# Two-layer eight-head graph attention with residuals and normalisation over sixteen graphs

A Trainium2 kernel in raw Bass, and a series of changes to it. Each change is traced through the code, then its result is given.

The kernel walks 32 units, one per graph and layer, in phases. Each phase attends over unit `u`, prepares unit `u + 1` (mask, transposes, projection, scores, exponentials) and ends unit `u - 1` (residual, normalisation, store). Inside a phase, eight heads of eight iterations run on the four compute queues, beside the DMAs of the sync queue, and each of the four works from slot tables such as `TURN_AT` and `APPLY`. PSUM holds four accumulators `acc`, the row scores `s_ps`, the projection `wide` and a shared bank `misc`; `y`, `y_parts`, `neg`, `pos` and `sums` pass each head between engines. Ordering between engines comes from counting semaphores, whose thresholds are computed from the unit, head and tile numbers.

## The inputs

The reference program's inputs, by name, type and shape:

~~~text
x: float32 [16, 1024, 512]
adj: int32 [16, 1024, 1024]
L0_gnn_W_proj: float32 [512, 512]
L0_gnn_W_att: float32 [8, 128]
L0_gnn_b_att: float32 [8]
L1_gnn_W: float32 [8, 512, 64]
L1_gnn_a1: float32 [8, 64]
L1_gnn_a2: float32 [8, 64]
~~~

## The kernel

This version passes the check below.

~~~python
import numpy as np
import concourse.bass as bass
from concourse import mybir
from contextlib import ExitStack
fp32 = mybir.dt.float32
bf16 = mybir.dt.bfloat16
fp8 = mybir.dt.float8e4
int32 = mybir.dt.int32
ALU = mybir.AluOpType
ACT = mybir.ActivationFunctionType
AX = mybir.AxisListType
P = 128
B, N, D = 16, 1024, 512
H, K = 8, 64
T = N // P
F = D // P
KD = K + 1
PARTS = 3
W3 = PARTS * KD
UNITS = 2 * B
SLOPE = 0.2
EPS = 1e-5
EDGE = 2.0 ** -6
SIGN_TO_EDGE = 4
CHUNK = 2
NCHUNK = T // CHUNK
PAIR = 2
PAIRS = T // PAIR
ACCS = 4
assert H * K == D
def gat_two_layers(nc, x, adj, W0, att0, b0, W1, a1, a2, ident_in, select_in, out):
    ctx = ExitStack()
    with ctx:
        def sb(name, shape, dt):
            return ctx.enter_context(nc.sbuf_tensor(name, shape, dt))
        def pb(name, shape, dt):
            return ctx.enter_context(nc.psum_tensor(name, shape, dt))
        def sem(name):
            return ctx.enter_context(nc.semaphore(name))
        ident = sb("ident", [P, P], fp32)
        ident_b = sb("ident_b", [P, P], bf16)
        ones = sb("ones", [P, P], fp32)
        select = sb("select", [P, H, P], bf16)
        weight = [sb(f"weight{l}", [P, F, D], fp32) for l in range(2)]
        score_w = [sb(f"score_w{l}", [P, F, 2 * H], fp32) for l in range(2)]
        score_b = sb("score_b", [P, 2, 2 * H], fp32)
        half_neg = sb("half_neg", [P, PAIR], fp32)
        xs = [sb(f"xs{p}", [P, T, D], fp32) for p in range(2)]
        mask = [sb(f"mask{p}", [P, T, N], fp8) for p in range(2)]
        adj_rows = sb("adj_rows", [P, 2, N], bf16)
        xT = sb("xT", [P, 2, F, P], fp32)
        h_ones = [sb(f"h_ones{q}", [P, T, H, KD], fp32) for q in range(2)]
        sd = [sb(f"sd{q}", [P, T, 2 * H], fp32) for q in range(2)]
        sT = [sb(f"sT{q}", [P, N], bf16) for q in range(2)]
        s_parts = sb("s_parts", [P, T, P], bf16)
        s_rest = sb("s_rest", [P, T, H], fp32)
        d_max = sb("d_max", [P, P], fp32)
        d_maxT = sb("d_maxT", [P, 1], fp32)
        d_diag = sb("d_diag", [P, H], fp32)
        d_top = sb("d_top", [P, H], fp32)
        zt = sb("zt", [P, T, H], fp32)
        args = sb("args", [P, 4, T, H], fp32)
        uvpq = [sb(f"uvpq{q}", [P, 4, T, H], fp32) for q in range(2)]
        h_sum = sb("h_sum", [P, D], fp32)
        h_mean = [sb(f"h_mean{q}", [P, H, K], fp32) for q in range(2)]
        neg = [sb(f"neg{k}", [P, T, N], fp8) for k in range(2)]
        pos = [sb(f"pos{k}", [P, T, N], fp8) for k in range(2)]
        y = sb("y", [P, 2, T, KD], fp32)
        y_parts = [sb(f"y_parts{k}", [P, 2, T, PARTS, KD], bf16) for k in range(2)]
        sums = [sb(f"sums{k}", [P, T, 2, KD], fp32) for k in range(2)]
        den = [sb(f"den{k}", [P, 3, T], fp32) for k in range(2)]
        o = sb("o", [P, T, D], fp32)
        stats = sb("stats", [P, T, 6], fp32)
        mv = sb("mv", [P, T, 2], fp32)
        rstd = sb("rstd", [P, T], fp32)
        shift = sb("shift", [P, T], fp32)
        staged = sb("staged", [P, 2, 2, D], fp32)
        s_ps = pb("s_ps", [P, N], fp32)
        acc = [pb(f"acc{k}", [P, 512], fp32) for k in range(ACCS)]
        misc = pb("misc", [P, 512], fp32)
        misc_b = misc[:, :].bitcast(bf16).rearrange("p (t n) -> p t n", t=T)
        wide = pb("wide", [P, 512], fp32)
        const_in = sem("const_in")
        w_in = sem("w_in")
        att_in = sem("att_in")
        x_in = [[sem(f"x_in{p}{k}") for k in range(PAIRS)] for p in range(2)]
        adj_in = [sem(f"adj_in{k}") for k in range(2)]
        out_stored = [sem(f"out_stored{k}") for k in range(2)]
        setup_dve = sem("setup_dve")
        setup_pool = sem("setup_pool")
        passed = sem("passed")
        s_rows = sem("s_rows")
        attended = sem("attended")
        xT_ps = sem("xT_ps")
        h_ps = sem("h_ps")
        sd_ps = sem("sd_ps")
        mask_ps = sem("mask_ps")
        guard_ps = sem("guard_ps")
        sT_ps = sem("sT_ps")
        mean_ps = sem("mean_ps")
        signed = sem("signed")
        xT_copied = sem("xT_copied")
        h_copied = sem("h_copied")
        exps = sem("exps")
        mean_copied = sem("mean_copied")
        rounded = sem("rounded")
        applied = sem("applied")
        acc_read = sem("acc_read")
        neg_made = sem("neg_made")
        edges = sem("edges")
        rest = sem("rest")
        sd_copied = sem("sd_copied")
        mask_copied = sem("mask_copied")
        guard = sem("guard")
        sT_made = sem("sT_made")
        sT_copied = sem("sT_copied")
        dens = sem("dens")
        residual = sem("residual")
        normed = sem("normed")
        scaled = sem("scaled")
        rest_v = sem("rest_v")
        combined = sem("combined")
        summed = sem("summed")
        rstds = sem("rstds")
        GUARD = 6
        def wait(eng, s, value):
            if not isinstance(value, int) or value > 0:
                eng.wait_ge(s, value)
        def stand_apart(eng):
            eng.sem_inc(passed, 1)
        def phases(eng, phase):
            phase(-1, 3)
            phase(0, 0)
            loops = B // 2 - 1
            with eng.Fori(0, loops) as i:
                for phi in (1, 2, 3):
                    phase(i, phi)
                phase(i + 1, 0)
            for phi in (1, 2, 3):
                phase(loops, phi)
            phase(loops + 1, 0)
        def parts_of(pair, phi):
            if not isinstance(pair, int):
                return True, True, True
            u = 4 * pair + phi
            return 0 <= u < UNITS, u + 1 < UNITS, u - 1 >= 0
        def next_phase(pair, phi):
            return (pair, phi + 1) if phi < 3 else (pair + 1, 0)
        def prev_phase(pair, phi):
            return (pair, phi - 1) if phi > 0 else (pair - 1, 3)
        def graph_of(pair, phi):
            return 2 * pair + phi % 2
        def mask_graph(pair, phi):
            return graph_of(*next_phase(pair, phi)) if phi in (0, 3) else None
        MASK_AT = [(0, 3), (2, 2), (3, 2), (3, 7), (4, 3), (4, 7), (5, 5), (6, 7)]
        TURN_AT = [(2, 5), (3, 0), (3, 3), (3, 6), (4, 1), (4, 4), (5, 0), (5, 3)]
        PROJECT_AT = [(2, 7), (3, 2), (3, 5), (3, 7), (4, 3), (4, 6), (5, 2), (5, 5)]
        def job(places, h, it):
            return places.index((h, it)) if (h, it) in places else None
        def heads_ahead(pair, phi, h):
            attn, prep, _ = parts_of(pair, phi)
            if h < H - 1:
                return (pair, phi, h + 1) if attn else None
            return (*next_phase(pair, phi), 0) if prep else None
        def head_behind(pair, phi, h):
            attn, _, ends = parts_of(pair, phi)
            if h > 0:
                return (pair, phi, h - 1) if attn else None
            return (*prev_phase(pair, phi), H - 1) if ends else None
        def unit(pair, phi):
            return 4 * pair + phi
        block = ctx.enter_context(nc.Block())
        @block.sync
        def _(sp):
            sp.dma_start(ident[:, :], ident_in).then_inc(const_in, 16)
            sp.dma_start(select[:, :, :].bitcast(mybir.dt.uint16), select_in).then_inc(const_in, 16)
            sp.dma_start(weight[0][:, :, :], W0.rearrange("(k p) o -> p k o", p=P)).then_inc(w_in, 16)
            for k in range(F):
                sp.dma_start(weight[1][:, k, :].rearrange("p (h o) -> p h o", h=H),
                             W1[:, k * P:(k + 1) * P, :].rearrange("h p o -> p h o")).then_inc(w_in, 16)
            for n, v in enumerate((att0[:, 0:K], att0[:, K:2 * K], a1, a2)):
                sp.dma_start(o[:, n, :].rearrange("p (h o) -> p h o", h=H),
                             v.rearrange("(a h) o -> a h o", a=1).to_broadcast([P, H, K])).then_inc(att_in, 16)
            sp.dma_start(score_b[:, 0, 0:H], b0.rearrange("(a h) -> a h", a=1).to_broadcast([P, H]))\
              .then_inc(att_in, 16)
            def load_x(g, p, k):
                tiles = slice(k * PAIR, (k + 1) * PAIR)
                src = x[bass.ds(g, 1)].rearrange("a (t p) d -> p (a t) d", p=P)
                sp.dma_start(xs[p][:, tiles, :], src[:, tiles, :]).then_inc(x_in[p][k], 16)
            for k in range(PAIRS):
                load_x(0, 0, k)
            def phase(pair, phi):
                attn, prep, ends = parts_of(pair, phi)
                done = T * unit(*prev_phase(pair, phi))
                g = graph_of(*prev_phase(pair, phi))
                final = ends and phi in (0, 3)
                for k in range(PAIRS):
                    if final:
                        wait(sp, applied, done + 2 * (k + 1))
                        dst = out[bass.ds(g, 1)].rearrange("a (t p) d -> p (a t) d", p=P)
                        sp.dma_start(dst[:, 2 * k:2 * k + 2, :], staged[:, k % 2, :, :])\
                          .then_inc(out_stored[k % 2], 16)
                    if prep and attn and phi in (0, 3):
                        load_x(mask_graph(pair, phi), (phi + 1) % 2, k)
            phases(sp, phase)
            for k in range(2):
                sp.wait_ge(out_stored[k], 16 * (2 * B + 1))
        @block.gpsimd
        def _(pool):
            def load_adj(g, it):
                src = adj[bass.ds(g, 1)].rearrange("a (t p) j -> p (a t) j", p=P)
                pool.dma_start(adj_rows[:, it % 2, :], src[:, it, :]).then_inc(adj_in[it % 2], 16)
            nc.gpsimd.memset(half_neg[:, :], -0.5).then_inc(setup_pool, 1)
            nc.gpsimd.memset(h_ones[0][:, :, :, K:KD], 1.0).then_inc(setup_pool, 1)
            nc.gpsimd.memset(h_ones[1][:, :, :, K:KD], 1.0).then_inc(setup_pool, 1)
            pool.wait_ge(setup_pool, 3)
            load_adj(0, 0)
            load_adj(0, 1)
            def scale_head(pair, phi, h):
                u, q = unit(pair, phi), phi % 2
                g = H * u + h
                if h == 0:
                    pool.wait_ge(exps, u + 1)
                    pool.wait_ge(h_copied, T * (u + 1))
                for k in range(2):
                    wait(pool, rest, 3 * g - 1 + k)
                    factor = uvpq[q][:, 2 + k, :, h:h + 1].to_broadcast([P, T, KD])
                    nc.gpsimd.tensor_tensor(y[:, k], h_ones[q][:, :, h, :], factor, ALU.mult).then_inc(scaled, 1)
            def rest_of_v(pair, phi, h):
                g = H * unit(pair, phi) + h
                pool.wait_ge(rounded, 4 * g + 1)
                nc.gpsimd.tensor_tensor(y[:, 0], y[:, 0], y_parts[h % 2][:, 0, :, 0, :], ALU.subtract)\
                  .then_inc(rest_v, 1)
            def combine_sums(pair, phi, h):
                u, q = unit(pair, phi), phi % 2
                g = H * u + h
                s = sums[h % 2]
                pool.wait_ge(acc_read, T * (g + 1))
                for k in range(2):
                    factor = uvpq[q][:, k, :, h:h + 1].to_broadcast([P, T, KD])
                    nc.gpsimd.tensor_tensor(s[:, :, k, :], s[:, :, k, :], factor, ALU.mult).then_inc(combined, 1)
                pool.wait_ge(combined, 6 * g + 2)
                nc.gpsimd.tensor_tensor(s[:, :, 0, :], s[:, :, 0, :], s[:, :, 1, :], ALU.add).then_inc(combined, 1)
            def divide_sums(pair, phi, h):
                u, q = unit(pair, phi), phi % 2
                g = H * u + h
                s, r = sums[h % 2], den[h % 2]
                o_h, fill = o[:, :, h * K:(h + 1) * K], s[:, :, 1, 0:K]
                pool.wait_ge(dens, 3 * g + 3)
                if h == 0:
                    wait(pool, residual, T * u)
                    pool.wait_ge(mean_copied, u + 1)
                nc.gpsimd.tensor_tensor(fill, r[:, 0:1, :].rearrange("p a t -> p t a").to_broadcast([P, T, K]),
                                        h_mean[q][:, h:h + 1, :].to_broadcast([P, T, K]), ALU.mult)\
                  .then_inc(combined, 1)
                nc.gpsimd.tensor_tensor(o_h, s[:, :, 0, 0:K],
                                        r[:, 2:3, :].rearrange("p a t -> p t a").to_broadcast([P, T, K]), ALU.mult)\
                  .then_inc(combined, 1)
                pool.wait_ge(combined, 6 * g + 5)
                nc.gpsimd.tensor_tensor(o_h, o_h, fill, ALU.add).then_inc(combined, 1)
            def rstd_pair(pair, phi, k):
                n = PAIRS * unit(pair, phi) + k
                tiles = slice(k * PAIR, (k + 1) * PAIR)
                pool.wait_ge(normed, 2 * PAIR * (n + 1))
                stand_apart(pool)
                nc.gpsimd.tensor_scalar(rstd[:, tiles], mv[:, tiles, 1], EPS, None, ALU.add).then_inc(rstds, 1)
                nc.gpsimd.tensor_scalar(shift[:, tiles], mv[:, tiles, 0], -1.0, None, ALU.mult).then_inc(rstds, 1)
                pool.wait_ge(rstds, 4 * n + 1)
                nc.gpsimd.tensor_tensor(rstd[:, tiles], rstd[:, tiles], half_neg[:, :], ALU.pow).then_inc(rstds, 1)
                pool.wait_ge(rstds, 4 * n + 3)
                nc.gpsimd.tensor_tensor(shift[:, tiles], shift[:, tiles], rstd[:, tiles], ALU.mult).then_inc(rstds, 1)
            def sum_tile(pair, phi, t):
                u, q = unit(pair, phi), phi % 2
                if t == 0:
                    return
                pool.wait_ge(h_copied, T * u + t + 1)
                if t == 1:
                    wait(pool, mean_ps, u)
                else:
                    pool.wait_ge(summed, (T - 1) * u + t - 1)
                first = h_ones[q][:, 0, :, 0:K] if t == 1 else h_sum[:, :].rearrange("p (h o) -> p h o", h=H)
                nc.gpsimd.tensor_tensor(h_sum[:, :].rearrange("p (h o) -> p h o", h=H), first,
                                        h_ones[q][:, t, :, 0:K], ALU.add).then_inc(summed, 1)
            def phase(pair, phi):
                attn, prep, ends = parts_of(pair, phi)
                if phi == 1 and not (isinstance(pair, int) and pair == B // 2 - 1):
                    pool.wait_ge(mask_ps, T * (2 * pair + 2))
                    for it in range(2):
                        load_adj(2 * pair + 2, it)
                for h in range(H):
                    ahead, behind = heads_ahead(pair, phi, h), head_behind(pair, phi, h)
                    norm = prev_phase(pair, phi) if ends and h in (2, 3) else None
                    if ahead:
                        scale_head(*ahead)
                    if norm and h == 2:
                        rstd_pair(*norm, 0)
                    if behind:
                        combine_sums(*behind)
                    if ahead:
                        rest_of_v(*ahead)
                    if norm and h == 3:
                        rstd_pair(*norm, 2)
                    if behind:
                        divide_sums(*behind)
                    if norm:
                        rstd_pair(*norm, 1 if h == 2 else 3)
                    for it in range(T):
                        if prep and job(PROJECT_AT, h, it) is not None:
                            sum_tile(*next_phase(pair, phi), job(PROJECT_AT, h, it))
                        t = job(MASK_AT, h, it)
                        if prep and phi in (0, 3) and t is not None and (t < T - 2 or phi == 3):
                            g = mask_graph(pair, phi)
                            pool.wait_ge(mask_ps, T * g + t + 1)
                            load_adj(g if t < T - 2 else g + 1, (t + 2) % T)
            phases(pool, phase)
        @block.scalar
        def _(act):
            def sign_tile(pair, phi, h, t):
                u, q = unit(pair, phi), phi % 2
                g = H * u + h
                if t == 0:
                    act.wait_ge(s_rows, g + 1)
                    act.wait_ge(sd_copied, T * (u + 1))
                    wait(act, attended, T * (g - 1))
                    stand_apart(act)
                nc.scalar.activation(neg[h % 2][:, t, :], s_ps[:, :], ACT.Sign,
                                     bias=sd[q][:, t, H + h:H + h + 1], saturate=False).then_inc(signed, 1)
            def round_part(pair, phi, h, part, k):
                g = H * unit(pair, phi) + h
                if part == 0:
                    act.wait_ge(scaled, 2 * g + k + 1)
                elif k == 0:
                    act.wait_ge(rest_v, g + 1)
                else:
                    act.wait_ge(rest, 3 * g + 1)
                nc.scalar.activation(y_parts[h % 2][:, k, :, part, :], y[:, k], ACT.Copy).then_inc(rounded, 1)
            def copy_xT(pair, phi, t):
                n = T * unit(pair, phi) + t
                act.wait_ge(xT_ps, n + 1)
                wait(act, sd_ps, n - 1)
                nc.scalar.activation(xT[:, t % 2], misc[:, :].rearrange("p (k n) -> p k n", k=F), ACT.Copy)\
                  .then_inc(xT_copied, 1)
            def copy_h(pair, phi, t):
                act.wait_ge(h_ps, T * unit(pair, phi) + t + 1)
                nc.scalar.activation(h_ones[phi % 2][:, t, :, 0:K], wide[:, :].rearrange("p (h o) -> p h o", h=H),
                                     ACT.Copy).then_inc(h_copied, 1)
            def apply_tile(pair, phi, t):
                u, p = unit(pair, phi), phi % 2
                k = t // PAIR
                dst = xs[p][:, t, :] if phi < 2 else staged[:, k % 2, t % PAIR, :]
                if t % PAIR == 0:
                    act.wait_ge(rstds, 4 * (PAIRS * u + k + 1))
                if phi >= 2 and t % PAIR == 0:
                    act.wait_ge(out_stored[k % 2], 16 * (2 * graph_of(pair, phi) + k // 2 + 1))
                nc.scalar.activation(dst, xs[p][:, t, :], ACT.Identity, bias=shift[:, t:t + 1], scale=rstd[:, t:t + 1])\
                  .then_inc(applied, 1)
            SIGNS = {0: (0, 1), 1: (2,), 2: (3,), 3: (4,), 4: (5,), 5: (6,), 6: (7,)}
            ROUND = {1: (0, 0), 2: (0, 1), 4: (1, 0), 5: (1, 1)}
            APPLY = {(2, 3): 0, (3, 0): 1, (3, 5): 2, (4, 0): 3}
            def phase(pair, phi):
                _, prep, ends = parts_of(pair, phi)
                nxt = next_phase(pair, phi)
                for h in range(H):
                    ahead = heads_ahead(pair, phi, h)
                    for it in range(T):
                        if h == 6 and it == 5 and prep:
                            act.wait_ge(guard, GUARD * (unit(*nxt) + 1))
                            nc.scalar.activation(uvpq[nxt[1] % 2][:, :, :, :], args[:, :, :, :], ACT.Exp)\
                              .then_inc(exps, 1)
                        if ahead:
                            for t in SIGNS.get(it, ()):
                                sign_tile(*ahead, t)
                            if it in ROUND:
                                round_part(*ahead, *ROUND[it])
                        if ends and (h, it) in APPLY:
                            for k in range(PAIR):
                                apply_tile(*prev_phase(pair, phi), PAIR * APPLY[h, it] + k)
                        if prep and job(TURN_AT, h, it) is not None:
                            copy_xT(*nxt, job(TURN_AT, h, it))
                        if prep and job(PROJECT_AT, h, it) is not None:
                            copy_h(*nxt, job(PROJECT_AT, h, it))
                    if h == 7 and prep:
                        act.wait_ge(mean_ps, unit(*nxt) + 1)
                        nc.scalar.activation(h_mean[nxt[1] % 2][:, :, :],
                                             wide[:, :].rearrange("p (h o) -> p h o", h=H), ACT.Copy,
                                             scale=1.0 / N).then_inc(mean_copied, 1)
            act.wait_ge(setup_pool, 3)
            phases(act, phase)
        @block.vector
        def _(dve):
            chain = [0]
            def link(ins):
                chain[0] += 1
                ins.then_inc(setup_dve, 1)
                dve.wait_ge(setup_dve, chain[0])
            nc.vector.memset(ones[:, :], 1.0)
            for k in range(2):
                nc.vector.memset(staged[:, k, :, :], 0.0).then_inc(out_stored[k], 16)
            nc.vector.memset(d_max[:, :], 0.0)
            nc.vector.memset(s_parts[:, :, :], 0.0)
            link(nc.vector.memset(score_b[:, 1, :], 0.0))
            link(nc.vector.memset(score_b[:, 0, H:2 * H], 0.0))
            dve.wait_ge(const_in, 32)
            link(nc.vector.tensor_copy(ident_b[:, :], ident[:, :]))
            dve.wait_ge(w_in, 16 * (1 + F))
            dve.wait_ge(att_in, 16 * 5)
            for l in range(2):
                for n in range(2):
                    vec = o[:, 2 * l + n, :].rearrange("p (a c) -> p a c", a=1).to_broadcast([P, F, D])
                    tmp = o[:, 4:4 + F, :]
                    link(nc.vector.tensor_tensor(tmp, weight[l][:, :, :], vec, ALU.mult))
                    link(nc.vector.tensor_reduce(score_w[l][:, :, n * H:(n + 1) * H],
                                                 tmp.rearrange("p k (h o) -> p k h o", h=H), AX.X, ALU.add))
            def read_acc(pair, phi, h, it):
                g = H * unit(pair, phi) + h
                dve.wait_ge(attended, T * g + it + 1)
                if it == 0:
                    wait(dve, combined, 6 * (g - 1))
                nc.vector.tensor_reduce(sums[h % 2][:, it],
                                        acc[it % ACCS][:, 0:2 * W3].rearrange("p (k s c) -> p k c s", k=2, s=PARTS),
                                        AX.X, ALU.add).then_inc(acc_read, 1)
            def make_edges(pair, phi, h, c):
                g = H * unit(pair, phi) + h
                tiles = slice(c * CHUNK, (c + 1) * CHUNK)
                n32, p32, m32 = (b[:, tiles, :].bitcast(int32) for b in (neg[h % 2], pos[h % 2], mask[phi % 2]))
                dve.wait_ge(signed, T * g + CHUNK * (c + 1))
                if phi < 2 and h == 0 and c == 0:
                    dve.wait_ge(mask_copied, T * (graph_of(pair, phi) + 1))
                nc.vector.scalar_tensor_tensor(n32, n32, SIGN_TO_EDGE, m32, ALU.logical_shift_right,
                                               ALU.bitwise_and).then_inc(neg_made, 1)
                dve.wait_ge(neg_made, NCHUNK * g + c + 1)
                nc.vector.tensor_tensor(p32, n32, m32, ALU.bitwise_xor).then_inc(edges, 1)
            def split_y(pair, phi, h, part, k):
                g = H * unit(pair, phi) + h
                yp = y_parts[h % 2]
                dve.wait_ge(rounded, 4 * g + 2 * part + k + 1)
                dst = y[:, k] if part == 0 else yp[:, k, :, 2, :]
                nc.vector.tensor_tensor(dst, y[:, k], yp[:, k, :, part, :], ALU.subtract).then_inc(rest, 1)
            def denominators(pair, phi, h):
                g = H * unit(pair, phi) + h
                s, r = sums[h % 2], den[h % 2]
                dve.wait_ge(combined, 6 * g + 3)
                nc.vector.tensor_scalar(r[:, 0, :], s[:, :, 0, K], 0.0, None, ALU.is_equal).then_inc(dens, 1)
                dve.wait_ge(dens, 3 * g + 1)
                nc.vector.tensor_tensor(r[:, 1, :], s[:, :, 0, K], r[:, 0, :], ALU.add).then_inc(dens, 1)
                dve.wait_ge(dens, 3 * g + 2)
                nc.vector.reciprocal(r[:, 2, :], r[:, 1, :]).then_inc(dens, 1)
            def add_residual(pair, phi, t):
                u, p = unit(pair, phi), phi % 2
                if t == 0:
                    dve.wait_ge(combined, 6 * H * (u + 1))
                if phi < 2:
                    nc.vector.scalar_tensor_tensor(xs[p][:, t, :], o[:, t, :], 0.0, xs[p][:, t, :], ALU.max, ALU.add)\
                      .then_inc(residual, 1)
                else:
                    nc.vector.tensor_tensor(xs[p][:, t, :], o[:, t, :], xs[p][:, t, :], ALU.add).then_inc(residual, 1)
            def norm_tile(pair, phi, t):
                n = T * unit(pair, phi) + t
                dve.wait_ge(residual, n + 1)
                nc.vector.bn_stats(stats[:, t, :], xs[phi % 2][:, t, :]).then_inc(normed, 1)
                dve.wait_ge(normed, 2 * n + 1)
                stand_apart(dve)
                nc.vector.bn_aggr(mv[:, t, :], stats[:, t, :]).then_inc(normed, 1)
            def copy_sd(pair, phi, t):
                u = unit(pair, phi)
                dve.wait_ge(sd_ps, T * u + t + 1)
                nc.vector.tensor_tensor(sd[phi % 2][:, t, :], misc[:, 0:2 * H], score_b[:, phi // 2, :], ALU.add)\
                  .then_inc(sd_copied, 1)
            def copy_mask(g, p, it):
                dve.wait_ge(mask_ps, T * g + it + 1)
                stand_apart(dve)
                nc.vector.tensor_scalar(mask[p][:, :, it * P:(it + 1) * P], misc_b, 0.0, EDGE, ALU.is_gt, ALU.mult, saturate=False)\
                  .then_inc(mask_copied, 1)
            def guard_a(pair, phi):
                u, q = unit(pair, phi), phi % 2
                s, d = sd[q][:, :, 0:H], sd[q][:, :, H:2 * H]
                dve.wait_ge(sd_copied, T * (u + 1))
                nc.vector.tensor_reduce(d_max[:, 0:H], d.rearrange("p t h -> p h t"), AX.X, ALU.max)\
                  .then_inc(guard, 1)
                nc.vector.tensor_copy(s_parts[:, :, 0:H], s).then_inc(sT_made, 1)
                dve.wait_ge(sT_made, 4 * u + 1)
                nc.vector.tensor_tensor(s_rest[:, :, :], s, s_parts[:, :, 0:H], ALU.subtract).then_inc(sT_made, 1)
                dve.wait_ge(sT_made, 4 * u + 2)
                nc.vector.tensor_copy(s_parts[:, :, H:2 * H], s_rest[:, :, :]).then_inc(sT_made, 1)
                dve.wait_ge(sT_made, 4 * u + 3)
                nc.vector.tensor_tensor(s_parts[:, :, 2 * H:3 * H], s_rest[:, :, :], s_parts[:, :, H:2 * H],
                                        ALU.subtract).then_inc(sT_made, 1)
            def guard_b(pair, phi):
                u = unit(pair, phi)
                dve.wait_ge(guard_ps, 2 * u + 1)
                nc.vector.tensor_reduce(d_maxT[:, :], misc[:, 0:P], AX.X, ALU.max).then_inc(guard, 1)
                dve.wait_ge(guard, GUARD * u + 2)
                nc.vector.tensor_scalar(d_diag[:, :], ident[:, 0:H], d_maxT[:, 0:1], None, ALU.mult)\
                  .then_inc(guard, 1)
            def guard_c(pair, phi):
                u, q = unit(pair, phi), phi % 2
                s, d = sd[q][:, :, 0:H], sd[q][:, :, H:2 * H]
                dve.wait_ge(guard_ps, 2 * u + 2)
                nc.vector.tensor_copy(d_top[:, :], misc[:, 0:H]).then_inc(guard, 1)
                dve.wait_ge(guard, GUARD * u + 4)
                top = d_top[:, :].rearrange("p (a h) -> p a h", a=1).to_broadcast([P, T, H])
                nc.vector.tensor_tensor(args[:, 2], d, top, ALU.subtract)
                nc.vector.tensor_tensor(zt[:, :, :], s, top, ALU.add).then_inc(guard, 1)
                dve.wait_ge(guard, GUARD * u + 5)
                nc.vector.tensor_scalar(args[:, 0], zt[:, :, :], 1.0 - SLOPE, 0.0, ALU.mult, ALU.min)
                nc.vector.tensor_scalar(args[:, 1], zt[:, :, :], SLOPE - 1.0, 0.0, ALU.mult, ALU.min)
                nc.vector.tensor_scalar(args[:, 3], args[:, 2], SLOPE, None, ALU.mult).then_inc(guard, 1)
            def copy_sT(pair, phi):
                dve.wait_ge(sT_ps, unit(pair, phi) + 1)
                nc.vector.tensor_copy(sT[phi % 2][:, :].rearrange("p (t n) -> p t n", t=T), misc_b)\
                  .then_inc(sT_copied, 1)
            SPLIT = {3: (0, 1), 5: (1, 0), 7: (1, 1)}
            EDGES = {1: 0, 3: 1, 5: 2, 7: 3}
            NORM = {(2, 0): 0, (2, 4): 1, (3, 1): 2, (3, 5): 3}
            def phase(pair, phi):
                attn, prep, ends = parts_of(pair, phi)
                nxt, prv = next_phase(pair, phi), prev_phase(pair, phi)
                for h in range(H):
                    ahead, behind = heads_ahead(pair, phi, h), head_behind(pair, phi, h)
                    for it in range(T):
                        if attn and it < T - 1:
                            read_acc(pair, phi, h, it)
                        if ahead and it in SPLIT:
                            split_y(*ahead, *SPLIT[it])
                        if ahead and it in EDGES:
                            make_edges(*ahead, EDGES[it])
                        if attn and it == T - 1:
                            read_acc(pair, phi, h, it)
                        if behind and it == 6:
                            denominators(*behind)
                        if ends and h == 1 and it < PAIRS:
                            for k in range(PAIR):
                                add_residual(*prv, PAIR * it + k)
                        if ends and (h, it) in NORM:
                            for k in range(PAIR):
                                norm_tile(*prv, PAIR * NORM[h, it] + k)
                        if prep and job(PROJECT_AT, h, it) is not None:
                            copy_sd(*nxt, job(PROJECT_AT, h, it))
                        if prep and phi in (0, 3) and job(MASK_AT, h, it) is not None:
                            copy_mask(mask_graph(pair, phi), (phi + 1) % 2, job(MASK_AT, h, it))
                        if prep and (h, it) == (5, 7):
                            guard_a(*nxt)
                        if prep and h == 6:
                            if it == 1:
                                guard_b(*nxt)
                            if it == 3:
                                guard_c(*nxt)
                            if it == 5:
                                copy_sT(*nxt)
            phases(dve, phase)
        @block.tensor
        def _(pe):
            def rows_of_s(pair, phi, h):
                u, q = unit(pair, phi), phi % 2
                g = H * u + h
                if h == 0:
                    pe.wait_ge(sT_copied, u + 1)
                wait(pe, signed, T * g)
                for k in range(2):
                    last = nc.tensor.matmul(s_ps[:, k * 512:(k + 1) * 512], select[:, h, :],
                                            sT[q][:, k * 512:(k + 1) * 512], start=True, stop=True)
                last.then_inc(s_rows, 1)
            def attend(pair, phi, h, it):
                g = H * unit(pair, phi) + h
                n = T * g + it
                wait(pe, acc_read, n - ACCS + 1)
                if it == 0:
                    pe.wait_ge(rest, 3 * g + 3)
                stand_apart(pe)
                cols = slice(it * P, (it + 1) * P)
                for k, edge in enumerate((pos[h % 2], neg[h % 2])):
                    for t in range(T):
                        if it == 0 and k == 0 and t % CHUNK == 0:
                            pe.wait_ge(edges, NCHUNK * g + t // CHUNK + 1)
                            stand_apart(pe)
                        last = nc.tensor.matmul(acc[it % ACCS][:, k * W3:(k + 1) * W3], edge[:, t, cols],
                                                y_parts[h % 2][:, k, t].rearrange("p s c -> p (s c)"),
                                                start=(t == 0), stop=(t == T - 1))
                last.then_inc(attended, 1)
            def transpose_mask(g, it):
                pe.wait_ge(adj_in[it % 2], 16 * (T // 2 * g + it // 2 + 1))
                for t in range(T):
                    last = nc.tensor.transpose(misc_b[:, t, :], adj_rows[:, it % 2, t * P:(t + 1) * P], ident_b[:, :])
                last.then_inc(mask_ps, 1)
            def transpose_x(pair, phi, t):
                u, p = unit(pair, phi), phi % 2
                if phi < 2:
                    if t % PAIR == 0:
                        pe.wait_ge(x_in[p][t // PAIR], 16 * (pair + 1))
                else:
                    pe.wait_ge(applied, T * (u - 2) + t + 1)
                for k in range(F):
                    last = nc.tensor.transpose(misc[:, k * P:(k + 1) * P], xs[p][:, t, k * P:(k + 1) * P], ident[:, :])
                last.then_inc(xT_ps, 1)
            def project(pair, phi, t):
                u, l = unit(pair, phi), phi // 2
                n = T * u + t
                pe.wait_ge(xT_copied, n + 1)
                if t == 0:
                    wait(pe, mean_copied, u)
                else:
                    pe.wait_ge(h_copied, n)
                for k in range(F):
                    last = nc.tensor.matmul(wide[:, :], xT[:, t % 2, k, :], weight[l][:, k, :],
                                            start=(k == 0), stop=(k == F - 1))
                last.then_inc(h_ps, 1)
                for k in range(F):
                    last = nc.tensor.matmul(misc[:, 0:2 * H], xT[:, t % 2, k, :], score_w[l][:, k, :],
                                            start=(k == 0), stop=(k == F - 1))
                last.then_inc(sd_ps, 1)
            def phase(pair, phi):
                attn, prep, ends = parts_of(pair, phi)
                nxt = next_phase(pair, phi)
                u = unit(*nxt)
                empty = (mask_copied, T * (2 * pair + 1 + phi)) if phi < 2 else (sT_copied, u)
                for h in range(H):
                    ahead = heads_ahead(pair, phi, h)
                    for it in range(T):
                        if ahead and (h, it) == (H - 1, 0):
                            rows_of_s(*ahead)
                        if it == T - 1 and h != H - 2:
                            after = (pair, phi, h + 2) if h < H - 2 else (*nxt, 1)
                            if (attn if h < H - 2 else prep):
                                rows_of_s(*after)
                        if attn:
                            attend(pair, phi, h, it)
                        if not prep:
                            continue
                        if job(TURN_AT, h, it) is not None:
                            wait(pe, *empty)
                            transpose_x(*nxt, job(TURN_AT, h, it))
                        if job(PROJECT_AT, h, it) is not None:
                            t = job(PROJECT_AT, h, it)
                            project(*nxt, t)
                            empty = (sd_copied, T * u + t + 1)
                        if h == 6 and it == 0:
                            wait(pe, *empty)
                            pe.wait_ge(guard, GUARD * u + 1)
                            nc.tensor.transpose(misc[:, 0:P], d_max[:, :], ident[:, :]).then_inc(guard_ps, 1)
                        if h == 6 and it == 2:
                            pe.wait_ge(guard, GUARD * u + 3)
                            nc.tensor.matmul(misc[:, 0:H], ones[:, :], d_diag[:, :], start=True, stop=True)\
                              .then_inc(guard_ps, 1)
                        if h == 6 and it == 4:
                            pe.wait_ge(guard, GUARD * u + 4)
                            pe.wait_ge(sT_made, 4 * (u + 1))
                            for t in range(T):
                                last = nc.tensor.transpose(misc_b[:, t, :], s_parts[:, t, :], ident_b[:, :])
                            last.then_inc(sT_ps, 1)
                            empty = (sT_copied, u + 1)
                        if phi in (0, 3) and job(MASK_AT, h, it) is not None:
                            g, t = mask_graph(pair, phi), job(MASK_AT, h, it)
                            wait(pe, *empty)
                            transpose_mask(g, t)
                            empty = (mask_copied, T * g + t + 1)
                        if h == 7 and it == 3:
                            pe.wait_ge(summed, (T - 1) * (u + 1))
                            pe.wait_ge(h_copied, T * (u + 1))
                            nc.tensor.matmul(wide[:, :], ones[:, :], h_sum[:, :], start=True, stop=True)\
                              .then_inc(mean_ps, 1)
            pe.wait_ge(setup_dve, 3 + 8)
            phases(pe, phase)
def kernel(x, adj, L0_gnn_W_proj, L0_gnn_W_att, L0_gnn_b_att, L1_gnn_W, L1_gnn_a1, L1_gnn_a2):
    import concourse.bacc as bacc
    from concourse.bass_utils import run_bass_kernel_spmd
    nc = bacc.Bacc("TRN2", target_bir_lowering=False, num_devices=1)
    select = np.zeros((P, H, P), np.uint16)
    for part in range(PARTS):
        for h in range(H):
            select[part * H + h, h, :] = 0x3F80
    ins = {
        "x": np.ascontiguousarray(x), "adj": np.ascontiguousarray(adj), "W0": np.ascontiguousarray(L0_gnn_W_proj),
        "att0": np.ascontiguousarray(L0_gnn_W_att), "b0": np.ascontiguousarray(L0_gnn_b_att),
        "W1": np.ascontiguousarray(L1_gnn_W), "a1": np.ascontiguousarray(L1_gnn_a1),
        "a2": np.ascontiguousarray(L1_gnn_a2), "ident": np.eye(P, dtype=np.float32), "select": select,
    }
    aps = [nc.dram_tensor(f"in_{n}", a.shape, mybir.dt.from_np(a.dtype), kind="ExternalInput").ap()
           for n, a in ins.items()]
    out = nc.dram_tensor("out_x", (B, N, D), fp32, kind="ExternalOutput").ap()
    gat_two_layers(nc, *aps, out)
    r = run_bass_kernel_spmd(nc, [{f"in_{n}": a for n, a in ins.items()}], core_ids=[0])
    return r.results[0]["out_x"]
~~~

## The check

Each version is built for the chip and then run in the instruction-level simulator with its race detector on. The run must end, and the outputs must be finite and agree with the reference within bounds. A version can fail by a data race (a PSUM bank conflict among them), a semaphore race, a deadlock, NaN or inf, wrong values, a read of memory that it has not written, or a refusal by the build. The simulator fills memory that was never written with NaN and refuses most reads of bytes that still belong to an earlier tile.

## Change 1, to the kernel above

~~~diff
--- before.py
+++ after.py
@@ -228,7 +228,7 @@
                     nc.gpsimd.tensor_tensor(y[:, k], h_ones[q][:, :, h, :], factor, ALU.mult).then_inc(scaled, 1)
             def rest_of_v(pair, phi, h):
                 g = H * unit(pair, phi) + h
-                pool.wait_ge(rounded, 4 * g + 1)
+                pool.wait_ge(rounded, 2 * g + 1)
                 nc.gpsimd.tensor_tensor(y[:, 0], y[:, 0], y_parts[h % 2][:, 0, :, 0, :], ALU.subtract)\
                   .then_inc(rest_v, 1)
             def combine_sums(pair, phi, h):
~~~

The change lowers the `rounded` threshold on which `rest_of_v` waits from `4 * g + 1` to `2 * g + 1`, leaving every other line as it was. Two things are to be checked: whether `rest_of_v` reads part 0 of `y_parts` only after the current head's `round_part` has written it, and whether its in-place write of `y[:, 0]` follows `round_part`'s read of that buffer.

`round_part` raises `rounded` four times per head: part 0 for `k` 0 and 1, then part 1 for both. Head `g` writes part 0 of `k` 0 at count `4 * g + 1`. For `g = 0` both formulas give 1. For `g = 1` the count needed is 5 and the wait asks for 3. `scale_head` of head 1 has already waited for `rest` at 3, whose `split_y` waited for `rounded` at 4, so the wait passes at once and part 0 of `y_parts[1]` can be read before it is written.

The same subtract takes `y[:, 0]` as its first operand. `scale_head` wrote that buffer for head 1, and only the path `scaled`, `round_part`, `rounded` at 5 tied that write to the subtract. The Trainium skill's GPSIMD Engine Reference says completion holds back only what waits on the semaphore, not the next Pool instruction.

The read of `y` therefore races with the Pool write. The in-place write may also overtake `round_part`'s read, which together with the unwritten `y_parts` harms a chip too.

Verdict: it fails with a data race.

Result: the version failed with a data race.

~~~text
RaceCondition: Single-core race (core 0)
READ(y) without proper synchronization with prior op WRITE(y) which is Pool instruction #29, but this READ is only synchronized with Pool instructions through #28.
Prior Instruction I-272 :  PL TensorTensor wait:S[rest]>=2 out=[dt.float32@y_set:[[1040, 128], [1, 520]]] in=[dt.float32@h_ones0_set+65:[[4160, 128], [520, 8], [1, 65]], dt.float32@uvpq0_set+129:[[256, 128], [8, 8], [0, 65]]] op=AluOpType.mult  update:S[scaled]++1
Current Instruction I-276 :  PL TensorTensor wait:S[rounded]>=3 out=[dt.float32@y_set:[[1040, 128], [1, 520]]] in=[dt.float32@y_set:[[1040, 128], [1, 520]], dt.bfloat16@y_parts1_set:[[3120, 128], [195, 8], [1, 65]]] op=AluOpType.subtract  update:S[rest_v]++1
~~~

## Change 2, to the kernel above

~~~diff
--- before.py
+++ after.py
@@ -152,9 +152,9 @@
             return 2 * pair + phi % 2
         def mask_graph(pair, phi):
             return graph_of(*next_phase(pair, phi)) if phi in (0, 3) else None
-        MASK_AT = [(0, 3), (2, 2), (3, 2), (3, 7), (4, 3), (4, 7), (5, 5), (6, 7)]
-        TURN_AT = [(2, 5), (3, 0), (3, 3), (3, 6), (4, 1), (4, 4), (5, 0), (5, 3)]
-        PROJECT_AT = [(2, 7), (3, 2), (3, 5), (3, 7), (4, 3), (4, 6), (5, 2), (5, 5)]
+        MASK_AT = [(0, 1), (0, 5), (2, 1), (3, 2), (4, 2), (4, 7), (5, 5), (6, 7)]
+        TURN_AT = [(2, 4), (3, 0), (3, 3), (3, 6), (4, 0), (4, 3), (5, 0), (5, 3)]
+        PROJECT_AT = [(2, 6), (3, 2), (3, 5), (3, 7), (4, 2), (4, 5), (5, 2), (5, 5)]
         def job(places, h, it):
             return places.index((h, it)) if (h, it) in places else None
         def heads_ahead(pair, phi, h):
@@ -289,21 +289,23 @@
                         load_adj(2 * pair + 2, it)
                 for h in range(H):
                     ahead, behind = heads_ahead(pair, phi, h), head_behind(pair, phi, h)
-                    norm = prev_phase(pair, phi) if ends and h in (2, 3) else None
+                    norm = prev_phase(pair, phi) if ends and h == 2 else None
                     if ahead:
                         scale_head(*ahead)
-                    if norm and h == 2:
-                        rstd_pair(*norm, 0)
+                    if norm:
+                        rstd_pair(*norm, 1)
                     if behind:
                         combine_sums(*behind)
                     if ahead:
                         rest_of_v(*ahead)
-                    if norm and h == 3:
+                    if norm:
                         rstd_pair(*norm, 2)
                     if behind:
                         divide_sums(*behind)
                     if norm:
-                        rstd_pair(*norm, 1 if h == 2 else 3)
+                        rstd_pair(*norm, 3)
+                    if ends and h == 1:
+                        rstd_pair(*prev_phase(pair, phi), 0)
                     for it in range(T):
                         if prep and job(PROJECT_AT, h, it) is not None:
                             sum_tile(*next_phase(pair, phi), job(PROJECT_AT, h, it))
@@ -356,14 +358,14 @@
                   .then_inc(applied, 1)
             SIGNS = {0: (0, 1), 1: (2,), 2: (3,), 3: (4,), 4: (5,), 5: (6,), 6: (7,)}
             ROUND = {1: (0, 0), 2: (0, 1), 4: (1, 0), 5: (1, 1)}
-            APPLY = {(2, 3): 0, (3, 0): 1, (3, 5): 2, (4, 0): 3}
+            APPLY = {(2, 1): 0, (2, 3): 1, (2, 6): 2, (3, 0): 3}
             def phase(pair, phi):
                 _, prep, ends = parts_of(pair, phi)
                 nxt = next_phase(pair, phi)
                 for h in range(H):
                     ahead = heads_ahead(pair, phi, h)
                     for it in range(T):
-                        if h == 6 and it == 5 and prep:
+                        if h == 6 and it == 6 and prep:
                             act.wait_ge(guard, GUARD * (unit(*nxt) + 1))
                             nc.scalar.activation(uvpq[nxt[1] % 2][:, :, :, :], args[:, :, :, :], ACT.Exp)\
                               .then_inc(exps, 1)
@@ -511,13 +513,15 @@
                   .then_inc(sT_copied, 1)
             SPLIT = {3: (0, 1), 5: (1, 0), 7: (1, 1)}
             EDGES = {1: 0, 3: 1, 5: 2, 7: 3}
-            NORM = {(2, 0): 0, (2, 4): 1, (3, 1): 2, (3, 5): 3}
+            NORM = {(1, 5): 0, (2, 0): 1, (2, 2): 2, (2, 4): 3}
             def phase(pair, phi):
                 attn, prep, ends = parts_of(pair, phi)
                 nxt, prv = next_phase(pair, phi), prev_phase(pair, phi)
                 for h in range(H):
                     ahead, behind = heads_ahead(pair, phi, h), head_behind(pair, phi, h)
                     for it in range(T):
+                        if prep and (h, it) == (6, 7):
+                            copy_sT(*nxt)
                         if attn and it < T - 1:
                             read_acc(pair, phi, h, it)
                         if ahead and it in SPLIT:
@@ -541,12 +545,10 @@
                         if prep and (h, it) == (5, 7):
                             guard_a(*nxt)
                         if prep and h == 6:
-                            if it == 1:
+                            if it == 2:
                                 guard_b(*nxt)
-                            if it == 3:
+                            if it == 4:
                                 guard_c(*nxt)
-                            if it == 5:
-                                copy_sT(*nxt)
             phases(dve, phase)
         @block.tensor
         def _(pe):
@@ -641,7 +643,7 @@
                             pe.wait_ge(guard, GUARD * u + 3)
                             nc.tensor.matmul(misc[:, 0:H], ones[:, :], d_diag[:, :], start=True, stop=True)\
                               .then_inc(guard_ps, 1)
-                        if h == 6 and it == 4:
+                        if h == 6 and it == 5:
                             pe.wait_ge(guard, GUARD * u + 4)
                             pe.wait_ge(sT_made, 4 * (u + 1))
                             for t in range(T):
@@ -658,6 +660,8 @@
                             pe.wait_ge(h_copied, T * (u + 1))
                             nc.tensor.matmul(wide[:, :], ones[:, :], h_sum[:, :], start=True, stop=True)\
                               .then_inc(mean_ps, 1)
+                    if ahead and not attn:
+                        rows_of_s(*ahead)
             pe.wait_ge(setup_dve, 3 + 8)
             phases(pe, phase)
 def kernel(x, adj, L0_gnn_W_proj, L0_gnn_W_att, L0_gnn_b_att, L1_gnn_W, L1_gnn_a1, L1_gnn_a2):
~~~

The change shifts the mask, transpose, projection, normalisation and guard slots, moves `copy_sT` and the `Exp`, and adds a `rows_of_s` call for phases without attention. Two things are to be checked: whether the reordered `rstd_pair` and `norm_tile` waits form no cycle with `apply_tile`, and whether `rows_of_s` fills `s_ps` and raises `s_rows` exactly once per head, in head order.

`norm_tile` raises `normed` twice per tile, and `NORM` now places its pairs at (1, 5), (2, 0), (2, 2) and (2, 4). Pool runs `rstd_pair` 0 at the end of head 1 and 1 to 3 in head 2. `divide_sums` in head 2 needs `denominators` at (2, 6), which needs `combine_sums`, issued before `rstd_pair` 2. `APPLY` takes each pair after its `rstd_pair`, and the norm slots wait for none of them. No circle forms.

In phase `(-1, 3)` at `h = 7` the tensor engine calls `rows_of_s` three times: head 0 at `it = 0`, head 1 at `it = 7` through `(*nxt, 1)`, and head 0 again through `if ahead and not attn:`. The third has `g = 0`, so its `signed` wait is skipped and `sT_copied` is already 1.

`sign_tile` for head 1 waits only for `s_rows` at 2, the second call. The third write of `s_ps` is unordered against its read of the same banks. The Trainium skill's PSUM page says the hardware does not arbitrate this, and `s_ps` then holds the wrong head.

Verdict: it fails with a data race.

Result: the version failed with a data race.

~~~text
PsumBankConflict: PSUM bank conflict (core 0): Activation READ(s_ps) and the earlier PE WRITE(s_ps) both use PSUM bank 0, partitions 0-31, and nothing orders them: the earlier instruction is PE instruction #176 and engine Activation is only synchronized with PE instructions through #175. Two engines may not access one 2048-byte PSUM bank within the same 32-partition quadrant at the same time, reads included and whether or not their bytes overlap (here partitions 0-127 on PE and 0-127 on Activation): the bank is one single-ported RAM per partition and the hardware does not arbitrate. On trn2 the NEFF runs to completion and NRT reports TRAINIUM_NC_ERROR_TYPE_PSUM_COLLISION (NRT_EXEC_COMPLETED_WITH_ERR, code 1004), a colliding read can return corrupted data and a colliding Activation or DVE write is mostly dropped; measured for every pairing of a PE write, an Activation read or write and a DVE read or write in one block, clean across quadrants and across banks. Order the two with a semaphore wait, or put them on different banks. (neuron-cc's scheduler fences such pairs, in a pass concourse does not run; Tile serializes the accesses to each PSUM bank.)
[cut]
~~~

## Change 3, to the kernel above

~~~diff
--- before.py
+++ after.py
@@ -109,6 +109,7 @@
         neg_made = sem("neg_made")
         edges = sem("edges")
         rest = sem("rest")
+        middle = sem("middle")
         sd_copied = sem("sd_copied")
         mask_copied = sem("mask_copied")
         guard = sem("guard")
@@ -228,7 +229,7 @@
                     nc.gpsimd.tensor_tensor(y[:, k], h_ones[q][:, :, h, :], factor, ALU.mult).then_inc(scaled, 1)
             def rest_of_v(pair, phi, h):
                 g = H * unit(pair, phi) + h
-                pool.wait_ge(rounded, 4 * g + 1)
+                pool.wait_ge(rounded, 2 * g + 1)
                 nc.gpsimd.tensor_tensor(y[:, 0], y[:, 0], y_parts[h % 2][:, 0, :, 0, :], ALU.subtract)\
                   .then_inc(rest_v, 1)
             def combine_sums(pair, phi, h):
@@ -325,15 +326,10 @@
                     stand_apart(act)
                 nc.scalar.activation(neg[h % 2][:, t, :], s_ps[:, :], ACT.Sign,
                                      bias=sd[q][:, t, H + h:H + h + 1], saturate=False).then_inc(signed, 1)
-            def round_part(pair, phi, h, part, k):
-                g = H * unit(pair, phi) + h
-                if part == 0:
-                    act.wait_ge(scaled, 2 * g + k + 1)
-                elif k == 0:
-                    act.wait_ge(rest_v, g + 1)
-                else:
-                    act.wait_ge(rest, 3 * g + 1)
-                nc.scalar.activation(y_parts[h % 2][:, k, :, part, :], y[:, k], ACT.Copy).then_inc(rounded, 1)
+            def high_part(pair, phi, h, k):
+                g = H * unit(pair, phi) + h
+                act.wait_ge(scaled, 2 * g + k + 1)
+                nc.scalar.activation(y_parts[h % 2][:, k, :, 0, :], y[:, k], ACT.Copy).then_inc(rounded, 1)
             def copy_xT(pair, phi, t):
                 n = T * unit(pair, phi) + t
                 act.wait_ge(xT_ps, n + 1)
@@ -355,7 +351,7 @@
                 nc.scalar.activation(dst, xs[p][:, t, :], ACT.Identity, bias=shift[:, t:t + 1], scale=rstd[:, t:t + 1])\
                   .then_inc(applied, 1)
             SIGNS = {0: (0, 1), 1: (2,), 2: (3,), 3: (4,), 4: (5,), 5: (6,), 6: (7,)}
-            ROUND = {1: (0, 0), 2: (0, 1), 4: (1, 0), 5: (1, 1)}
+            HIGH = {1: 0, 2: 1}
             APPLY = {(2, 3): 0, (3, 0): 1, (3, 5): 2, (4, 0): 3}
             def phase(pair, phi):
                 _, prep, ends = parts_of(pair, phi)
@@ -370,8 +366,8 @@
                         if ahead:
                             for t in SIGNS.get(it, ()):
                                 sign_tile(*ahead, t)
-                            if it in ROUND:
-                                round_part(*ahead, *ROUND[it])
+                            if it in HIGH:
+                                high_part(*ahead, HIGH[it])
                         if ends and (h, it) in APPLY:
                             for k in range(PAIR):
                                 apply_tile(*prev_phase(pair, phi), PAIR * APPLY[h, it] + k)
@@ -430,12 +426,23 @@
                                                ALU.bitwise_and).then_inc(neg_made, 1)
                 dve.wait_ge(neg_made, NCHUNK * g + c + 1)
                 nc.vector.tensor_tensor(p32, n32, m32, ALU.bitwise_xor).then_inc(edges, 1)
-            def split_y(pair, phi, h, part, k):
+            def rest_of_q(pair, phi, h):
+                g = H * unit(pair, phi) + h
+                dve.wait_ge(rounded, 2 * g + 2)
+                nc.vector.tensor_tensor(y[:, 1], y[:, 1], y_parts[h % 2][:, 1, :, 0, :], ALU.subtract)\
+                  .then_inc(rest, 1)
+            def middle_part(pair, phi, h, k):
+                g = H * unit(pair, phi) + h
+                if k == 0:
+                    dve.wait_ge(rest_v, g + 1)
+                else:
+                    dve.wait_ge(rest, 3 * g + 1)
+                nc.vector.tensor_copy(y_parts[h % 2][:, k, :, 1, :], y[:, k]).then_inc(middle, 1)
+            def low_part(pair, phi, h, k):
                 g = H * unit(pair, phi) + h
                 yp = y_parts[h % 2]
-                dve.wait_ge(rounded, 4 * g + 2 * part + k + 1)
-                dst = y[:, k] if part == 0 else yp[:, k, :, 2, :]
-                nc.vector.tensor_tensor(dst, y[:, k], yp[:, k, :, part, :], ALU.subtract).then_inc(rest, 1)
+                dve.wait_ge(middle, 2 * g + 2 - k)
+                nc.vector.tensor_tensor(yp[:, k, :, 2, :], y[:, k], yp[:, k, :, 1, :], ALU.subtract).then_inc(rest, 1)
             def denominators(pair, phi, h):
                 g = H * unit(pair, phi) + h
                 s, r = sums[h % 2], den[h % 2]
@@ -509,7 +516,6 @@
                 dve.wait_ge(sT_ps, unit(pair, phi) + 1)
                 nc.vector.tensor_copy(sT[phi % 2][:, :].rearrange("p (t n) -> p t n", t=T), misc_b)\
                   .then_inc(sT_copied, 1)
-            SPLIT = {3: (0, 1), 5: (1, 0), 7: (1, 1)}
             EDGES = {1: 0, 3: 1, 5: 2, 7: 3}
             NORM = {(2, 0): 0, (2, 4): 1, (3, 1): 2, (3, 5): 3}
             def phase(pair, phi):
@@ -518,16 +524,20 @@
                 for h in range(H):
                     ahead, behind = heads_ahead(pair, phi, h), head_behind(pair, phi, h)
                     for it in range(T):
-                        if attn and it < T - 1:
-                            read_acc(pair, phi, h, it)
-                        if ahead and it in SPLIT:
-                            split_y(*ahead, *SPLIT[it])
+                        if behind and it == 4:
+                            denominators(*behind)
+                        if ahead and it == 4:
+                            rest_of_q(*ahead)
+                            middle_part(*ahead, 1)
+                        if ahead and it == 5:
+                            middle_part(*ahead, 0)
+                            low_part(*ahead, 0)
+                        if ahead and it == 6:
+                            low_part(*ahead, 1)
                         if ahead and it in EDGES:
                             make_edges(*ahead, EDGES[it])
-                        if attn and it == T - 1:
+                        if attn:
                             read_acc(pair, phi, h, it)
-                        if behind and it == 6:
-                            denominators(*behind)
                         if ends and h == 1 and it < PAIRS:
                             for k in range(PAIR):
                                 add_residual(*prv, PAIR * it + k)
~~~

The change moves the middle rounding of `y` from the scalar to the vector engine, adds semaphore `middle`, moves `denominators` from iteration 6 to 4, and moves `read_acc` behind `make_edges` in every iteration. Two things are to be checked: whether the thresholds on `rounded`, `rest` and `middle` match each head's increments in issue order, and whether the vector engine's reordered waits can all be met without a cycle through `combined`, `signed` and `acc_read`.

`high_part` raises `rounded` twice per head, `k` 0 then 1. `rest_of_v` waits for `2 * g + 1` and `rest_of_q` for `2 * g + 2`. The vector engine then issues `rest_of_q` (`rest` `3 * g + 1`), `middle_part` of `k` 1 (`middle` `2 * g + 1`), `middle_part` of `k` 0 behind `rest_v` (`2 * g + 2`), and `low_part` 0 and 1 (`rest` `3 * g + 2`, `3 * g + 3`). The threshold `2 * g + 2 - k` matches that reversed order. The next `scale_head` refills each half of `y` at exactly those last two counts, and `attend` starts at the third.

`denominators` at iteration 4 needs `combine_sums`, which needs the eight `acc_read` counts of the head behind, all issued one head earlier; in head 2 `rstd_pair` 0 before it needs only slot (2, 0). `make_edges` chunk `c`, at iteration `2c + 1`, needs signs that the scalar engine issues by iteration `2c`. While `read_acc` of tile 4 stands behind these waits, tiles 0 to 3 are read, so four accumulators let `attend` run to tile 7. Every wait points backwards.

Verdict: it passes the check.

Result: the version passed the check.

## Change 4, to the kernel above

~~~diff
--- before.py
+++ after.py
@@ -289,21 +289,23 @@
                         load_adj(2 * pair + 2, it)
                 for h in range(H):
                     ahead, behind = heads_ahead(pair, phi, h), head_behind(pair, phi, h)
-                    norm = prev_phase(pair, phi) if ends and h in (2, 3) else None
+                    norm = prev_phase(pair, phi) if ends and h == 2 else None
                     if ahead:
                         scale_head(*ahead)
-                    if norm and h == 2:
-                        rstd_pair(*norm, 0)
+                    if norm:
+                        rstd_pair(*norm, 1)
                     if behind:
                         combine_sums(*behind)
                     if ahead:
                         rest_of_v(*ahead)
-                    if norm and h == 3:
+                    if norm:
                         rstd_pair(*norm, 2)
                     if behind:
                         divide_sums(*behind)
                     if norm:
-                        rstd_pair(*norm, 1 if h == 2 else 3)
+                        rstd_pair(*norm, 3)
+                    if ends and h == 1:
+                        rstd_pair(*prev_phase(pair, phi), 0)
                     for it in range(T):
                         if prep and job(PROJECT_AT, h, it) is not None:
                             sum_tile(*next_phase(pair, phi), job(PROJECT_AT, h, it))
@@ -356,14 +358,14 @@
                   .then_inc(applied, 1)
             SIGNS = {0: (0, 1), 1: (2,), 2: (3,), 3: (4,), 4: (5,), 5: (6,), 6: (7,)}
             ROUND = {1: (0, 0), 2: (0, 1), 4: (1, 0), 5: (1, 1)}
-            APPLY = {(2, 3): 0, (3, 0): 1, (3, 5): 2, (4, 0): 3}
+            APPLY = {(2, 1): 0, (2, 3): 1, (2, 6): 2, (3, 0): 3}
             def phase(pair, phi):
                 _, prep, ends = parts_of(pair, phi)
                 nxt = next_phase(pair, phi)
                 for h in range(H):
                     ahead = heads_ahead(pair, phi, h)
                     for it in range(T):
-                        if h == 6 and it == 5 and prep:
+                        if h == 6 and it == 6 and prep:
                             act.wait_ge(guard, GUARD * (unit(*nxt) + 1))
                             nc.scalar.activation(uvpq[nxt[1] % 2][:, :, :, :], args[:, :, :, :], ACT.Exp)\
                               .then_inc(exps, 1)
@@ -511,13 +513,15 @@
                   .then_inc(sT_copied, 1)
             SPLIT = {3: (0, 1), 5: (1, 0), 7: (1, 1)}
             EDGES = {1: 0, 3: 1, 5: 2, 7: 3}
-            NORM = {(2, 0): 0, (2, 4): 1, (3, 1): 2, (3, 5): 3}
+            NORM = {(1, 5): 0, (2, 0): 1, (2, 2): 2, (2, 4): 3}
             def phase(pair, phi):
                 attn, prep, ends = parts_of(pair, phi)
                 nxt, prv = next_phase(pair, phi), prev_phase(pair, phi)
                 for h in range(H):
                     ahead, behind = heads_ahead(pair, phi, h), head_behind(pair, phi, h)
                     for it in range(T):
+                        if prep and (h, it) == (6, 7):
+                            copy_sT(*nxt)
                         if attn and it < T - 1:
                             read_acc(pair, phi, h, it)
                         if ahead and it in SPLIT:
@@ -541,12 +545,10 @@
                         if prep and (h, it) == (5, 7):
                             guard_a(*nxt)
                         if prep and h == 6:
-                            if it == 1:
+                            if it == 2:
                                 guard_b(*nxt)
-                            if it == 3:
+                            if it == 4:
                                 guard_c(*nxt)
-                            if it == 5:
-                                copy_sT(*nxt)
             phases(dve, phase)
         @block.tensor
         def _(pe):
@@ -616,12 +618,8 @@
                 for h in range(H):
                     ahead = heads_ahead(pair, phi, h)
                     for it in range(T):
-                        if ahead and (h, it) == (H - 1, 0):
+                        if ahead and attn and it == h // (H - 1):
                             rows_of_s(*ahead)
-                        if it == T - 1 and h != H - 2:
-                            after = (pair, phi, h + 2) if h < H - 2 else (*nxt, 1)
-                            if (attn if h < H - 2 else prep):
-                                rows_of_s(*after)
                         if attn:
                             attend(pair, phi, h, it)
                         if not prep:
@@ -641,7 +639,7 @@
                             pe.wait_ge(guard, GUARD * u + 3)
                             nc.tensor.matmul(misc[:, 0:H], ones[:, :], d_diag[:, :], start=True, stop=True)\
                               .then_inc(guard_ps, 1)
-                        if h == 6 and it == 4:
+                        if h == 6 and it == 5:
                             pe.wait_ge(guard, GUARD * u + 4)
                             pe.wait_ge(sT_made, 4 * (u + 1))
                             for t in range(T):
@@ -658,6 +656,8 @@
                             pe.wait_ge(h_copied, T * (u + 1))
                             nc.tensor.matmul(wide[:, :], ones[:, :], h_sum[:, :], start=True, stop=True)\
                               .then_inc(mean_ps, 1)
+                    if ahead and not attn:
+                        rows_of_s(*ahead)
             pe.wait_ge(setup_dve, 3 + 8)
             phases(pe, phase)
 def kernel(x, adj, L0_gnn_W_proj, L0_gnn_W_att, L0_gnn_b_att, L1_gnn_W, L1_gnn_a1, L1_gnn_a2):
~~~

The change advances normalisation, moves the guard steps, `Exp` and `copy_sT` later, and issues `rows_of_s` for the head ahead early in each head, or at its end without attention. Two things are to be checked: whether `rows_of_s` runs once per head, in the order `s_rows` counts, across the prologue, and whether `rstd_pair`'s waits on `normed` form no cycle with `combine_sums` and `divide_sums`.

In phase `(-1, 3)` `attn` is false and `ahead` exists only at `h = 7`, so the call after the iteration loop issues unit 0, head 0, and `s_rows` becomes 1. With attention, `it == h // (H - 1)` is 0 for heads 0 to 6 and 1 for head 7, giving heads 1 to 7 and then the next unit's head 0. The last unit has no `ahead` at `h = 7`. That is 256 calls in order of `g`, each behind `signed` at `T * g`, when the previous head's reads of `s_ps` are done. The call at (7, 1) needs `copy_sT`, which stands at (6, 7) on the vector engine.

`rstd_pair` `k` needs `normed` through tile `2k + 1`. Pair 0 needs slot (1, 5), and pairs 1 to 3 need (2, 0), (2, 2) and (2, 4). In head 2 Pool runs pair 1, `combine_sums`, `rest_of_v`, pair 2, `divide_sums`, pair 3. `denominators` at (2, 6) needs only that `combine_sums`, and `divide_sums` needs those `dens`. The norm slots in head 2 all precede (2, 6), so no wait runs back.

Verdict: it passes the check.

Result: the version passed the check.

## Change 5, on top of change 4

~~~diff
--- before.py
+++ after.py
@@ -152,9 +152,9 @@
             return 2 * pair + phi % 2
         def mask_graph(pair, phi):
             return graph_of(*next_phase(pair, phi)) if phi in (0, 3) else None
-        MASK_AT = [(0, 3), (2, 2), (3, 2), (3, 7), (4, 3), (4, 7), (5, 5), (6, 7)]
-        TURN_AT = [(2, 5), (3, 0), (3, 3), (3, 6), (4, 1), (4, 4), (5, 0), (5, 3)]
-        PROJECT_AT = [(2, 7), (3, 2), (3, 5), (3, 7), (4, 3), (4, 6), (5, 2), (5, 5)]
+        MASK_AT = [(0, 1), (0, 5), (2, 1), (3, 2), (4, 2), (4, 7), (5, 5), (6, 7)]
+        TURN_AT = [(2, 4), (3, 0), (3, 3), (3, 6), (4, 0), (4, 3), (5, 0), (5, 3)]
+        PROJECT_AT = [(2, 6), (3, 2), (3, 5), (3, 7), (4, 2), (4, 5), (5, 2), (5, 5)]
         def job(places, h, it):
             return places.index((h, it)) if (h, it) in places else None
         def heads_ahead(pair, phi, h):
@@ -365,7 +365,7 @@
                 for h in range(H):
                     ahead = heads_ahead(pair, phi, h)
                     for it in range(T):
-                        if h == 6 and it == 6 and prep:
+                        if h == 6 and it == 5 and prep:
                             act.wait_ge(guard, GUARD * (unit(*nxt) + 1))
                             nc.scalar.activation(uvpq[nxt[1] % 2][:, :, :, :], args[:, :, :, :], ACT.Exp)\
                               .then_inc(exps, 1)
~~~

The change moves several mask, transpose and projection slots, all earlier, and issues the `Exp` one iteration sooner, at iteration 5 of head 6. Two things are to be checked: whether `guard_c` can raise `guard` to the awaited count while the scalar engine is held at the `Exp`, and whether each new user of `misc` waits through `empty` until the previous contents have been copied out.

`guard` counts six per unit: one in `guard_a` at (5, 7), two in `guard_b` at (6, 2), three in `guard_c` at (6, 4). The tensor engine feeds them at (6, 0) and (6, 2), after that iteration's `attend`. When the scalar engine stops at (6, 5) it has issued signs 0 to 5 and three `round_part` calls. In head 6 up to (6, 4) the vector engine needs from it only signs 0 to 3 and `rounded` at `4 * g + 2`, both issued by iteration 2. `guard_c` therefore reaches `GUARD * (u + 1)` without the `Exp`.

In `misc`, each `transpose_x` and `transpose_mask` waits for `empty`, which names the last copy: `mask_copied`, `sd_copied` or `sT_copied`. No mask slot falls between a turn and its projection; at (3, 2), (4, 2) and (5, 5) the projection is issued first. `project` itself waits for `xT_copied`. The guard matmul waits for `3` counts of `guard`, after `guard_b` read the bank, and the transposes of `s_parts` wait for 4, after `d_top` was copied. The vector engine copies in the same order, so every overwrite follows a completed read.

Verdict: it passes the check.

Result: the version passed the check.

## Change 6, to the kernel above

~~~diff
--- before.py
+++ after.py
@@ -152,9 +152,9 @@
             return 2 * pair + phi % 2
         def mask_graph(pair, phi):
             return graph_of(*next_phase(pair, phi)) if phi in (0, 3) else None
-        MASK_AT = [(0, 3), (2, 2), (3, 2), (3, 7), (4, 3), (4, 7), (5, 5), (6, 7)]
-        TURN_AT = [(2, 5), (3, 0), (3, 3), (3, 6), (4, 1), (4, 4), (5, 0), (5, 3)]
-        PROJECT_AT = [(2, 7), (3, 2), (3, 5), (3, 7), (4, 3), (4, 6), (5, 2), (5, 5)]
+        MASK_AT = [(0, 1), (0, 5), (2, 1), (3, 2), (4, 2), (4, 7), (5, 5), (6, 7)]
+        TURN_AT = [(2, 4), (3, 0), (3, 3), (3, 6), (4, 0), (4, 3), (5, 0), (5, 3)]
+        PROJECT_AT = [(2, 6), (3, 2), (3, 5), (3, 7), (4, 2), (4, 5), (5, 2), (5, 5)]
         def job(places, h, it):
             return places.index((h, it)) if (h, it) in places else None
         def heads_ahead(pair, phi, h):
~~~

The change replaces the slot tables `MASK_AT`, `TURN_AT` and `PROJECT_AT`, moving several mask transposes, x transposes and projections to earlier iterations. Two things are to be checked: whether each `transpose_x` of the second layer can obtain its `applied` count from the unmoved `APPLY` slots without a cycle, and whether `misc` and `adj_rows` are each reused only after their previous contents have been read.

For the second layer `transpose_x` of tile `t` waits for `applied` at `T * (u - 2) + t + 1`. `APPLY` yields tiles 0 and 1 at (2, 3), 2 and 3 at (3, 0), 4 and 5 at (3, 5), 6 and 7 at (4, 0). `TURN_AT` asks for tile 0 at (2, 4), tile 2 at (3, 3), tile 4 at (4, 0) and tile 6 at (5, 0), each later. The chain behind (2, 3) is `rstd_pair` 0, then norm slot (2, 0), then residuals in head 1. For (3, 5) it is norm slot (3, 1); for (3, 0) and (4, 0) it is norm slots (2, 4) and (3, 5), with `divide_sums` behind `denominators` at (2, 6) and (3, 6). None needs the tensor engine beyond work already issued, so no circle forms.

In `misc`, `transpose_x` and `transpose_mask` wait for `empty`, the count of the last copy, and `project` waits for `xT_copied`. No mask slot lies between a turn and its projection, and at (3, 2), (4, 2) and (5, 5) the projection comes first on both engines. For `adj_rows`, Pool waits for `mask_ps` at `T * g + t + 1`, when row `t` has been read, before `load_adj` refills slot `t % 2`; `transpose_mask` waits for the matching `adj_in` count.

Verdict: it passes the check.

Result: the version passed the check.

## Change 7, on top of change 5

~~~diff
--- before.py
+++ after.py
@@ -365,7 +365,7 @@
                 for h in range(H):
                     ahead = heads_ahead(pair, phi, h)
                     for it in range(T):
-                        if h == 6 and it == 5 and prep:
+                        if h == 6 and it == 6 and prep:
                             act.wait_ge(guard, GUARD * (unit(*nxt) + 1))
                             nc.scalar.activation(uvpq[nxt[1] % 2][:, :, :, :], args[:, :, :, :], ACT.Exp)\
                               .then_inc(exps, 1)
@@ -545,10 +545,12 @@
                         if prep and (h, it) == (5, 7):
                             guard_a(*nxt)
                         if prep and h == 6:
-                            if it == 2:
+                            if it == 1:
                                 guard_b(*nxt)
-                            if it == 4:
+                            if it == 3:
                                 guard_c(*nxt)
+                            if it == 5:
+                                copy_sT(*nxt)
             phases(dve, phase)
         @block.tensor
         def _(pe):
~~~

The change moves `guard_b` and `guard_c` one iteration earlier, the `Exp` one later, and adds a `copy_sT` call at iteration 5 of head 6. Two things are to be checked: whether the guard steps, the tensor engine's matching transposes and the `Exp` can each be reached without a cycle, and whether `sT_copied` advances by the one count per unit that `rows_of_s` and `empty` assume.

`guard_a` at (5, 7) gives the tensor engine its count for the transpose at (6, 0). `guard_b` at (6, 1) reads that and releases the matmul at (6, 2), which releases `guard_c` at (6, 3). The transposes of `s_parts` at (6, 5) need count 4, and the `Exp` at (6, 6) needs 6. Each step looks back, so no circle forms.

The version it starts from already calls `copy_sT` at (6, 7), before `read_acc`, and that call stays. Each unit now copies twice, both waiting for `sT_ps` at `u + 1`. In the prologue nothing stands between the two on the vector queue, and no wait asks for the first copy's `sT_copied`. Both write `sT[0]`; the Trainium skill's VectorE page says the gap between instructions is no data-visibility fence. The two writes race.

`sT_copied` also gains two per unit. `transpose_mask` at (6, 7) may refill `misc` once the first copy counts, so the second can copy mask bits, and later `rows_of_s` waits pass early. Those need the first copy's increment; the second copy is queued without it, so its clash comes first.

Verdict: it fails with a data race.

Result: the version failed with a data race.

~~~text
RaceCondition: Single-core race (core 0)
WRITE(sT0) without proper synchronization with prior op WRITE(sT0) which is DVE instruction #45, but this WRITE is only synchronized with DVE instructions through #41.
Prior Instruction I-5225 : DVE TensorCopy wait:S[sT_ps]>=1 out=[dt.bfloat16@sT0_set:[[1024, 128], [1, 1024]]] in=[dt.bfloat16@misc_set:[[1024, 128], [1, 1024]]]  update:S[sT_copied]++1
Current Instruction I-5227 : DVE TensorCopy wait:S[sT_ps]>=1 out=[dt.bfloat16@sT0_set:[[1024, 128], [1, 1024]]] in=[dt.bfloat16@misc_set:[[1024, 128], [1, 1024]]]  update:S[sT_copied]++1
~~~
